# A change to a kernel

A Trainium2 kernel in raw Bass. Each change is traced through the code before it is run; then its result is given, and at the end why.

## The inputs

From the reference program:

~~~python
kernel_name = 'mk_perceiver_d2_seqx_r2_13f1aa'
~~~

The reference program's inputs, by name, type and shape:

~~~text
x: float32 [16, 64, 512]
ctx_1024: float32 [16, 1601, 512]
mask_Bx1xSxS2_bk1: bool [16, 1, 64, 1601]
L0_xattn_w_sim: float32 [1536]
L0_xattn_b_sim: float32 [1]
L0_xattn_W_qv: float32 [2048, 512]
L0_xattn_b_qv: float32 [512]
L0_attn_Wq: float32 [512, 512]
L0_attn_bq: float32 [512]
L0_attn_Wk: float32 [512, 512]
L0_attn_bk: float32 [512]
L0_attn_Wv: float32 [512, 512]
L0_attn_bv: float32 [512]
L0_attn_Wo: float32 [512, 512]
L0_attn_bo: float32 [512]
L0_ffn_router_w: float32 [512, 8]
L0_ffn_router_b: float32 [8]
L0_ffn_routed_w1: float32 [8, 512, 256]
L0_ffn_routed_w3: float32 [8, 512, 256]
L0_ffn_routed_w2: float32 [8, 256, 512]
L0_ffn_shared_w1: float32 [2, 512, 256]
L0_ffn_shared_w3: float32 [2, 512, 256]
L0_ffn_shared_w2: float32 [2, 256, 512]
L1_xattn_Wq: float32 [512, 512]
L1_xattn_bq: float32 [512]
L1_xattn_Wk: float32 [512, 512]
L1_xattn_bk: float32 [512]
L1_xattn_Wv: float32 [512, 512]
L1_xattn_bv: float32 [512]
L1_xattn_Wo: float32 [512, 512]
L1_xattn_bo: float32 [512]
L1_attn_Wq: float32 [512, 512]
L1_attn_Wk: float32 [512, 512]
L1_attn_Wv: float32 [512, 512]
L1_attn_lq1: float32 [16]
L1_attn_lq2: float32 [16]
L1_attn_lk1: float32 [16]
L1_attn_lk2: float32 [16]
L1_attn_Wo: float32 [512, 512]
L1_attn_bo: float32 [512]
L1_attn_ln1_g: float32 [512]
L1_attn_ln1_b: float32 [512]
L1_attn_ln2_g: float32 [512]
L1_attn_ln2_b: float32 [512]
L1_attn_W1: float32 [2048, 512]
L1_attn_b1: float32 [2048]
L1_attn_W2: float32 [512, 2048]
L1_attn_b2: float32 [512]
L1_ffn_w1: float32 [2048, 512]
L1_ffn_conv_w: float32 [2048, 1, 3]
L1_ffn_conv_b: float32 [2048]
L1_ffn_w2: float32 [512, 2048]
~~~

## The kernel

This version passes the check below. Parts that the changes do not touch are left out, as marked.

~~~python
from contextlib import ExitStack
import concourse.bass as bass
from concourse import mybir
ALU = mybir.AluOpType
ACT = mybir.ActivationFunctionType
AX = mybir.AxisListType
F32 = mybir.dt.float32
F32R = mybir.dt.float32r
BF16 = mybir.dt.bfloat16
U8 = mybir.dt.uint8
I8 = mybir.dt.int8
U32 = mybir.dt.uint32
P = 128
# ... lines 14 to 16 left out
TOKENS = BATCH * SEQ
TILES = TOKENS // P
# ... lines 19 to 22 left out
class Space:
    def __init__(self, nc, ctx, stage, side="left"):
        self.nc, self.ctx, self.stage, self.side = nc, ctx, stage, side
    def sb(self, name, shape, dt=F32):
        return self.ctx.enter_context(self.nc.sbuf_tensor(f"{self.stage}_{name}", shape, dt, side=self.side))
    def ps(self, name, shape, dt=F32):
        return self.ctx.enter_context(self.nc.psum_tensor(f"{self.stage}_{name}", shape, dt))
# ... lines 30 to 34 left out
def tile_of(buf, t):
    if isinstance(buf, Halves):
        h, t = divmod(t, TILES // HALVES)
        return buf.halves[h][:, :, t * P:(t + 1) * P]
    return buf[:, :, t * P:(t + 1) * P]
# ... lines 40 to 52 left out
def split_hi(nc, hi, x):
    return nc.scalar.activation(hi, x, ACT.Copy)
def split_lo(nc, lo, x, hi):
    return nc.vector.tensor_tensor(lo, x, hi.bitcast(F32), ALU.subtract)
# ... lines 57 to 59 left out
    for number, after in zip(free, free[1:] + [None]):
# ... lines 61 to 64 left out
def norm_stage(nc, stage, x_sb, xn, ident, gamma=None, beta=None, y=None, yT=None, hi=None, lo=None,
               prefetch=None, clear=False):
    with ExitStack() as ctx:
# ... lines 68 to 80 left out
        turned = s.ps("turned", [P, 4, D])
        affine_loaded, var_ready, sd_ready = s.sem("affine_loaded"), s.sem("var_ready"), s.sem("sd_ready")
        chain, normed, mid, shift_ready = s.sem("chain"), s.sem("normed"), s.sem("mid"), s.sem("shift_ready")
        turned_ready, hi_ready, lo_ready = s.sem("turned_ready"), s.sem("hi_ready"), s.sem("lo_ready")
# ... lines 85 to 162 left out
class TileNorm:
    def __init__(self, nc, ctx, stage, x, ident, hi, lo, y, groups, gamma=None, beta=None, kept=None, affine=None, turned=None, side="left"):
        s = Space(nc, ctx, stage, side)
        self.nc, self.x, self.ident, self.hi, self.lo, self.y = nc, x, ident, hi, lo, y
# ... lines 167 to 173 left out
        self.turned = turned if turned is not None else s.ps("turned", [P, 4, D])
        self.chain, self.var_ready, self.sd_ready, self.mid = (s.sem(n) for n in ("chain", "var_ready", "sd_ready", "mid"))
        self.normed, self.turned_ready, self.hi_ready, self.lo_ready = (
            s.sem(n) for n in ("normed", "turned_ready", "hi_ready", "lo_ready"))
# ... lines 178 to 196 left out
        last = v.tensor_scalar(self.ve[:, 0, t0:t1], self.mv[:, t0:t1, 1], EPS, None, ALU.add)
# ... lines 198 to 234 left out
    def low(self, dve, t):
        dve.wait_ge(self.hi_ready, t + 1)
        split_lo(self.nc, tile_of(self.lo, t), self.bank(t).rearrange("p (k c) -> p k c", k=KC),
                 tile_of(self.hi, t)).then_inc(self.lo_ready, 1)
# ... lines 239 to 244 left out
    def high(self, act, t):
        act.wait_ge(self.turned_ready, t + 1)
        split_hi(self.nc, tile_of(self.hi, t), self.bank(t).rearrange("p (k c) -> p k c", k=KC)).then_inc(self.hi_ready, 1)
    def turn(self, pe, t):
        banks = self.turned.shape[1]
        pe.wait_ge(self.normed, t + 1)
        if t >= banks:
            pe.wait_ge(self.lo_ready, t - banks + 1)
        for k in range(KC):
            last = pe.transpose(self.bank(t)[:, k * P:(k + 1) * P], self.y[:, t % self.ring, k * P:(k + 1) * P], self.ident[:])
        last.then_inc(self.turned_ready, 1)
GROUP = 512
GROUPS = 4
GROUP_W = [GROUP] * 3 + [KEYS - 3 * GROUP]
KT = -(-KEYS // P)
# ... lines 260 to 316 left out
def bidaf_scores_stage(nc, hcwT, ident, loads, hq, neg_max, hc, w1_sb, w1_loaded, sc, prefetch):
    with ExitStack() as ctx:
# ... lines 319 to 325 left out
        nm = s.sb("nm", [P, 1])
# ... lines 327 to 330 left out
        S = s.ps("S", [P, GROUPS, 512])
        turned = s.ps("turned", [P, 3, 512])
        hqp = s.ps("hqp", [P, 512])
        q_staged, scored, max_ready, exp_done = s.sem("q_staged"), s.sem("scored"), s.sem("max_ready"), s.sem("exp_done")
        unit_turned, kept_act, kept_dve = s.sem("unit_turned"), s.sem("kept_act"), s.sem("kept_dve")
        summed, hq_stored, chain = s.sem("summed"), s.sem("hq_stored"), s.sem("chain")
# ... lines 337 to 369 left out
        with nc.Block() as block:
            @block.sync
            def _(sp):
                for t in range(TILES):
                    if t + 1 < TILES:
# ... lines 375 to 377 left out
                        for g in range(GROUPS):
                            sp.wait_ge(summed, GROUPS * t + g + 1)
# ... lines 380 to 386 left out
            def _(pe):
# ... lines 388 to 398 left out
                def scores(t, g):
                    if g == 0:
                        pe.wait_ge(q_staged, t + 1)
                        wait_after(pe, exp_done, GROUPS * t)
                    js = slice(g * GROUP, g * GROUP + GROUP_W[g])
                    pe.wait_ge(loads.cols_loaded[g], 16 * t + 16)
                    for n in range(*BUNCH[g]):
                        wait_kept(pe, t, n)
                    for k in range(KC):
                        for b in range(2):
                            last = pe.matmul(S[64 * b:64 * b + 64, g, 0:GROUP_W[g]], q[:, k, 64 * b:64 * b + 64], (cols0, cols1)[b][:, k, js],
                                             start=(k == 0), stop=(k == KC - 1))
                    last.then_inc(scored, 1)
                def turn_weights(t, g):
                    n0, n1 = BUNCH[g]
                    u = FIRST_BUNCH + g
                    pe.wait_ge(exp_done, GROUPS * t + g + 1)
# ... lines 416 to 420 left out
                def weigh(t, g):
# ... lines 422 to 429 left out
                    last.then_inc(summed, 1)
# ... lines 431 to 448 left out
            def _(dve):
# ... lines 450 to 462 left out
                for t in range(TILES):
                    keep_odd(t, *BUNCH[0])
                    for g in range(GROUPS):
# ... lines 466 to 468 left out
                        last = nc.vector.reduce_max(mx[:, g:g + 1], S[:, g, 0:GROUP_W[g]], AX.X)
                    last.then_inc(chain, 1)
                    dve.wait_ge(chain, CHAIN * t + 1)
                    nc.vector.tensor_reduce(nm[:], mx[:], AX.X, ALU.max, negate=True).then_inc(max_ready, 1)
# ... lines 473 to 475 left out
                    dve.wait_ge(max_ready, t + 1)
                    nc.vector.tensor_copy(neg_max[:, t:t + 1], nm[:]).then_inc(chain, 1)
                    dve.wait_ge(exp_done, GROUPS * t + GROUPS)
                    nc.vector.reduce_sum(rsum[:], rs[:], AX.X).then_inc(chain, 1)
# ... lines 480 to 488 left out
                    nc.vector.reduce_sum(sc[:, t:t + 1], hcw1[:], AX.X).then_inc(chain, 1)
                    dve.wait_ge(chain, CHAIN * t + 5)
                    dve.wait_ge(summed, GROUPS * t + GROUPS)
                    nc.vector.tensor_scalar(hq[:, t * D:(t + 1) * D], hqp[:], rinv[:], None, ALU.mult).then_inc(hq_stored, 1)
            @block.scalar
            def _(act):
# ... lines 495 to 497 left out
                for t in range(TILES):
# ... lines 499 to 501 left out
                    act.wait_ge(max_ready, t + 1)
                    for g in range(GROUPS):
                        js = slice(g * GROUP, g * GROUP + GROUP_W[g])
                        nc.scalar.activation(a[:, js], S[:, g, 0:GROUP_W[g]], ACT.Exp, bias=nm[:, 0:1],
                                             accum_out=rs[:, g:g + 1]).then_inc(exp_done, 1)
# ... lines 507 to 511 left out
def bidaf_merge_stage(nc, x_sb, hc, hq, neg_max, sc, ident, b_sim, W, bias, w_raw, w_loaded, norm, Wq):
    FC = 4 * KC
    HC_PART, HQ_PART, HH_PART, HB_PART = range(4)
    with ExitStack() as ctx:
# ... lines 516 to 521 left out
        bias_sb, bsim_sb = s.sb("bias", [P, D]), s.sb("bsim", [P, 1])
# ... lines 523 to 527 left out
        turned = s.ps("turned", [P, 4, 512])
        out = s.ps("out", [P, 2, 512])
        bar = s.ps("bar", [P, 512])
        norm.turned = s.ps("small", [P, 1, 512])
# ... lines 532 to 535 left out
        m_ready, m_turned, max_sub, exp_done, e_ready, batt_turned = (s.sem(n) for n in
            ("m_ready", "m_turned", "max_sub", "exp_done", "e_ready", "batt_turned"))
# ... lines 538 to 546 left out
        with nc.Block() as block:
            @block.sync
            def _(sp):
                sp.dma_start(bsim_sb[:], rows_of(b_sim, P)).then_inc(small_loaded, 16)
                sp.dma_start(bias_sb[:], rows_of(bias, P)).then_inc(small_loaded, 16)
# ... lines 552 to 567 left out
            def _(dve):
# ... lines 569 to 573 left out
                def low(t, c):
                    dve.wait_ge(f_hi_ready[c], t + 1)
                    nc.vector.tensor_tensor(part(f_lo, t, c), turned_part(c), part(f_hi, t, c).bitcast(F32), ALU.subtract)\
                        .then_inc(f_lo_ready[c], 1)
                def w_low(c):
                    dve.wait_ge(w_hi_ready, c + 1)
                    split_lo(nc, w_lo[:, 4 * c:4 * c + 4, :], raw(c), w_hi[:, 4 * c:4 * c + 4, :]).then_inc(w_lo_ready, 1)
# ... lines 581 to 599 left out
                link(nc.vector.tensor_tensor(m[:], sc[:], neg_max[:], ALU.subtract))
# ... lines 601 to 608 left out
                link(nc.vector.tensor_reduce(mm[:], mT[:].rearrange("t (b i) -> t b i", b=2), AX.X, ALU.max))
# ... lines 610 to 614 left out
                dve.wait_ge(exp_done, 1)
                link(nc.vector.reduce_sum(es[:], eT[:].rearrange("t (b i) -> t b i", b=2), AX.X))
# ... lines 617 to 659 left out
            def _(act):
                def w_high(c):
                    act.wait_ge((w_loaded if c < 2 else more_loaded)[c % 2], 16)
                    split_hi(nc, w_hi[:, 4 * c:4 * c + 4, :], raw(c)).then_inc(w_hi_ready, 1)
                def high(t, c):
                    if t >= 2:
                        act.wait_ge(out_ready, t - 1)
                    act.wait_ge(f_turned[c], t + 1)
                    split_hi(nc, part(f_hi, t, c), turned_part(c)).then_inc(f_hi_ready[c], 1)
# ... lines 669 to 673 left out
                nc.scalar.activation(eT[:], mT[:], ACT.Exp).then_inc(exp_done, 1)
# ... lines 675 to 701 left out
                def turn(t, c):
                    if c == HH_PART:
                        pe.wait_ge(hh_ready, t + 1)
                    if c == HB_PART:
                        pe.wait_ge(hb_ready, t + 1)
                    if t:
                        pe.wait_ge(f_hi_ready[c], t)
                        pe.wait_ge(f_lo_ready[c], t)
                    src = (hc[:, t, :], hq[:, t * D:(t + 1) * D], hh[:, t % 2, :], hb[:, t % 2, :])[c]
                    for k in range(KC):
                        last = pe.transpose(turned[:, c, k * P:(k + 1) * P], src[:, k * P:(k + 1) * P], ident[:])
                    last.then_inc(f_turned[c], 1)
# ... lines 714 to 765 left out
def context_layers(nc, x_sb, ident, ctx_rows, ctx_cols, w_sim, b_sim, W, bias, Wq, bq, Wk, bk, Wv, bv, Wo, bo,
                   late, experts):
    with ExitStack() as held:
        r = Space(nc, held, "attn0", "right")
        with ExitStack() as ctx:
# ... lines 771 to 773 left out
            neg_max, sc = s.sb("neg_max", [P, TILES]), s.sb("sc", [P, TILES])
# ... lines 775 to 778 left out
            with ExitStack() as inner:
# ... lines 780 to 789 left out
                bidaf_scores_stage(nc, hcwT, ident, loads, hq, neg_max, hc, w1_sb, w1_loaded, sc, load_first)
            a_hi, a_lo = Halves(r.sb("a_hi0", [P, KC, HALF], F32R)), Halves(r.sb("a_lo0", [P, KC, HALF], F32R))
            norm = TileNorm(nc, held, "n1", x_sb, ident, a_hi, a_lo, w_raw[:, 1], TOKEN_GROUPS, turned=(), side="right")
            bidaf_merge_stage(nc, x_sb, hc, hq, neg_max, sc, ident, b_sim, W, bias, w_raw, w_loaded, norm, Wq)
# ... lines 794 to 796 left out
            qT, kT, v = r.sb("qT", [P, KC, TOKENS]), r.sb("kT", [P, KC, TOKENS]), r.sb("v", [P, TILES, D])
            project_stage(nc, "pj0", a_hi, a_lo, [(FEATURES, Wq, bq, D**-0.5, qT), (FEATURES, Wk, bk, 1.0, kT),
                                                 (TOKENWISE, Wv, bv, 1.0, v)], weights=(w_raw, w_hi, w_lo), loaded=True, norm=norm, ahead=Wo, clear=True)
        start = ExpertStart(nc, late, x_sb, ident, *experts)
        causal_attention_stage(nc, qT, kT, v, ident, a_hi, a_lo, start.load)
# ... lines 802 to 804 left out
def project_stage(nc, stage, a_hi, a_lo, jobs, prefetch=None, weights=None, first=None, loaded=False, norm=None, feeds=None,
                  ahead=None, warm=None, clear=False, following=None):
    N = len(jobs)
    UNITS = 8
    pieces = 0 if first is not None else KC
    with ExitStack() as ctx:
# ... lines 811 to 816 left out
        norm_turned = s.ps("turned", [P, 4, D]) if norm is not None or feeds is not None else None
# ... lines 818 to 820 left out
        out_ps = s.ps("out", [P, 4, 512])
# ... lines 822 to 842 left out
        with nc.Block() as block:
            @block.sync
            def _(sp):
                for k in range(0 if loaded else pieces):
                    sp.dma_start(raw[:, 0, k, :], jobs[0][1][k * P:(k + 1) * P, :]).then_inc(first_loaded[k], 16)
                for j, (kind, W, bias, scale, out) in enumerate(jobs):
                    if bias is not None:
                        if kind == FEATURES:
                            with nc.allow_non_contiguous_dma(reason="512 values, once"):
                                sp.dma_start(bias_col[:, j, :], bias.rearrange("(k p) -> p k", p=P)).then_inc(bias_loaded, 16)
                        else:
                            sp.dma_start(bias_row[:, j, :], rows_of(bias, P)).then_inc(bias_loaded, 16)
# ... lines 855 to 864 left out
            def _(act):
                def take(j):
# ... lines 867 to 869 left out
                    split_hi(nc, w_hi[:, j % 2, :, :], raw[:, j % 2, :, :]).then_inc(w_hi_ready, 1)
                def keep(j, u):
                    kind, W, bias, scale, out = jobs[j]
                    act.wait_ge(produced, UNITS * j + u + 1)
                    m, h = unit(j, u)
                    nc.scalar.activation(out[:, m, h * HALF:(h + 1) * HALF], out_ps[:, u % 4, :], ACT.Identity,
                                         bias=bias_scaled[:, j, m:m + 1] if biased[j] else 0.0,
                                         scale=scale).then_inc(stored_act, 1)
                for k in range(pieces):
                    if not loaded:
                        act.wait_ge(first_loaded[k], 16)
                    split_hi(nc, w_hi[:, 0, k, :], raw[:, 0, k, :]).then_inc(w_hi_ready, 1)
# ... lines 882 to 925 left out
            def _(dve):
                for k in range(pieces):
                    dve.wait_ge(w_hi_ready, k + 1)
                    split_lo(nc, w_lo[:, 0, k, :], raw[:, 0, k, :], w_hi[:, 0, k, :]).then_inc(w_lo_ready, 1)
                if n_bias:
                    dve.wait_ge(bias_loaded, 16 * n_bias)
                    for j, (kind, W, bias, scale, out) in enumerate(jobs):
# ... lines 933 to 937 left out
                def take(j):
                    dve.wait_ge(w_hi_ready, pieces + j)
                    split_lo(nc, w_lo[:, j % 2, :, :], raw[:, j % 2, :, :], w_hi[:, j % 2, :, :]).then_inc(w_lo_ready, 1)
# ... lines 941 to 951 left out
                for j, (kind, W, bias, scale, out) in enumerate(jobs):
# ... lines 953 to 974 left out
            def _(pool):
# ... lines 976 to 978 left out
                for j, (kind, W, bias, scale, out) in enumerate(jobs):
# ... lines 980 to 984 left out
            def _(pe):
                for j, (kind, W, bias, scale, out) in enumerate(jobs):
                    if j:
                        pe.wait_ge(w_lo_ready, pieces + j)
                    for u in range(UNITS):
# ... lines 990 to 996 left out
                        if norm is not None and j == 0 and u == 4:
                            pe.wait_ge(norm.lo_ready, TILES)
                        for k in range(KC):
                            if j == 0 and u == 0 and pieces:
                                pe.wait_ge(w_lo_ready, k + 1)
                            if kind == FEATURES:
                                m, h = unit(j, u)
                                ws = slice(m * P, (m + 1) * P)
                                last = product(pe, out_ps[:, u % 4, :], high_of(j)[:, k, ws], low_of(j)[:, k, ws],
                                               half_of(a_hi, k, h), half_of(a_lo, k, h), k == 0, k == KC - 1)
                            else:
                                last = product(pe, out_ps[:, u % 4, :], tile_of(a_hi, u)[:, k, :], tile_of(a_lo, u)[:, k, :],
                                               high_of(j)[:, k, :], low_of(j)[:, k, :], k == 0, k == KC - 1)
                        last.then_inc(produced, 1)
                        if norm is not None and j == 0 and u in (1, 2):
                            norm.turn(pe, 2 * u + 2)
                            norm.turn(pe, 2 * u + 3)
                        if feeds is not None and u in (5, 6):
                            feeds.turn(pe, 2 * u - 10)
# ... lines 1016 to 1034 stand in the diff
                prefetch(sp)
            @block.gpsimd
            def _(pool):
                nc.gpsimd.memset(causal[:], 0.0).then_inc(mask_steps, 1)
                pool.wait_ge(mask_steps, 1)
                nc.gpsimd.affine_select(out=causal[:], in_=causal[:], compare_op=ALU.is_ge, fill=NEVER, base=0,
                                        pattern=[[-1, P]], channel_multiplier=1).then_inc(mask_steps, 1)
                pool.wait_ge(mask_steps, 2)
                nc.gpsimd.memset(causal[SEQ:P, 0:SEQ], NEVER).then_inc(mask_steps, 1)
# ... lines 1044 to 1112 stand in the diff
    sp.dma_start(raw13[:, 0, :, :], w1[e].rearrange("(k p) h -> p k h", p=P)).then_inc(w13_loaded, 16)
    sp.dma_start(raw13[:, 1, :, :], w3[e].rearrange("(k p) h -> p k h", p=P)).then_inc(w13_loaded, 16)
    if between is not None:
        between(sp)
    sp.dma_start(raw2[:], w2[e].rearrange("(k p) n -> p k n", p=P)).then_inc(w2_loaded, 16)
class ExpertStart:
    def __init__(self, nc, ctx, x_sb, ident, router_w, router_b, w1, w3, w2):
        s = Space(nc, ctx, "moe")
        self.nc, self.router_w, self.router_b, self.routed = nc, router_w, router_b, (w1, w3, w2)
        self.a_hi, self.a_lo = s.sb("a_hi", [P, KC, TOKENS], F32R), s.sb("a_lo", [P, KC, TOKENS], F32R)
        self.raw13, self.raw2 = s.sb("raw13", [P, 2, KC, HID]), s.sb("raw2", [P, HC, D])
        self.w13_hi, self.w13_lo = s.sb("w13_hi", [P, 2, KC, HID], F32R), s.sb("w13_lo", [P, 2, KC, HID], F32R)
        self.router_raw, self.router_bias = s.sb("router", [P, KC, EXPERTS]), s.sb("router_bias", [EXPERTS, 1])
        self.r_hi, self.r_lo = s.sb("r_hi", [P, KC, P], F32R), s.sb("r_lo", [P, KC, P], F32R)
        y = s.sb("xn", [P, 3, D])
        self.router_loaded, self.w13_loaded, self.w2_loaded = s.sem("router_loaded"), s.sem("w13_loaded"), s.sem("w2_loaded")
# ... lines 1129 to 1138 left out
    def scalar(self, act):
        act.wait_ge(self.r_cleared, 2)
        split_hi(self.nc, self.r_hi[:, :, 0:EXPERTS], self.router_raw[:]).then_inc(self.r_hi_ready, 1)
        for j in range(2):
            split_hi(self.nc, self.w13_hi[:, j], self.raw13[:, j]).then_inc(self.w13_hi_ready, 1)
    def vector(self, dve):
# ... lines 1145 to 1147 left out
        split_lo(self.nc, self.r_lo[:, :, 0:EXPERTS], self.router_raw[:], self.r_hi[:, :, 0:EXPERTS])
        for i in range(4):
            j, ks = i // 2, slice(2 * (i % 2), 2 * (i % 2) + 2)
            dve.wait_ge(self.w13_hi_ready, j + 1)
            split_lo(self.nc, self.w13_lo[:, j, ks], self.raw13[:, j, ks], self.w13_hi[:, j, ks]).then_inc(self.w13_lo_ready, 1)
def experts_stage(nc, x_sb, ident, start, routed, shared, cross):
    N = EXPERTS + SHARED
    UNITS = HALVES * HC
    LAST = N - 1
    with ExitStack() as ctx:
# ... lines 1158 to 1174 left out
        H = s.ps("H", [P, 2, 2, 512])
        O = s.ps("O", [P, 4, 512])
        norm.turned, feeds.turned = O[:, 1:4, :], O
# ... lines 1178 to 1185 left out
        with nc.Block() as block:
# ... lines 1187 to 1202 left out
            def _(act):
                def split13(n):
                    act.wait_ge(w13_loaded, 32 * n + 32)
                    act.wait_ge(h_produced, UNITS * n)
                    for j in range(2):
                        split_hi(nc, w13_hi[:, j], raw13[:, j]).then_inc(w13_hi_ready, 1)
                def split2(n):
                    act.wait_ge(w2_loaded, 16 * n + 16)
                    wait_after(act, o_produced, TILES * n)
                    split_hi(nc, w2_hi[:], raw2[:]).then_inc(w2_hi_ready, 1)
# ... lines 1213 to 1215 left out
                def high(n, u):
                    act.wait_ge(h32_ready, UNITS * n + u + 1)
                    split_hi(nc, hidden(h_hi, u), h32[:, u % 2, :]).then_inc(h_hi_ready, 1)
                def logits(h):
                    act.wait_ge(l_ready, h + 1)
                    nc.scalar.activation(lT[:, h * HALF:(h + 1) * HALF], O[0:EXPERTS, 0, :], ACT.Identity, bias=start.router_bias[:, 0:1])\
# ... lines 1222 to 1248 left out
                nc.scalar.activation(e1[:], diff[:], ACT.Exp).then_inc(e1_ready, 1)
# ... lines 1250 to 1274 left out
            def _(dve):
# ... lines 1276 to 1280 left out
                def split13(n, i):
                    dve.wait_ge(w13_hi_ready, 2 * n + i // 2 + 1)
                    j, ks = i // 2, slice(2 * (i % 2), 2 * (i % 2) + 2)
                    split_lo(nc, w13_lo[:, j, ks], raw13[:, j, ks], w13_hi[:, j, ks]).then_inc(w13_lo_ready, 1)
                def split2(n):
                    dve.wait_ge(w2_hi_ready, n + 1)
                    split_lo(nc, w2_lo[:], raw2[:], w2_hi[:]).then_inc(w2_lo_ready, 1)
# ... lines 1288 to 1295 left out
                def low(n, u):
                    dve.wait_ge(h_hi_ready, UNITS * n + u + 1)
                    split_lo(nc, hidden(h_lo, u), h32[:, u % 2, :], hidden(h_hi, u)).then_inc(h_lo_ready, 1)
# ... lines 1299 to 1386 left out
            def _(pe):
# ... lines 1388 to 1431 left out
                pe.wait_ge(norm.lo_ready, TILES)
# ... lines 1433 to 1453 left out
                for m in range(HC):
                    for t in range(4, TILES):
                        pe.wait_ge(feeds.lo_ready, t - 3)
# ... lines 1457 to 1462 left out
HG = P // HEAD
GR = HEADS // HG
KG = 402
KP = 4 * KG
# ... lines 1467 to 1469 left out
class CrossLoads:
    def __init__(self, nc, ctx, x_sb, ident, x_kept, ctx_cols, mask, Wq, Wk, bk, Wv, bv):
        s = Space(nc, ctx, "cl", "right")
        self.nc, self.ctx, self.ident = nc, ctx, ident
# ... lines 1474 to 1498 left out
    def open_operands(self, ctx):
        s = Space(self.nc, ctx, "xa")
        self.c_hi, self.c_lo = s.sb("c_hi", [P, KC, KP], F32R), s.sb("c_lo", [P, KC, KP], F32R)
        self.wv_hi, self.wv_lo = s.sb("wv_hi", [P, KC, D], F32R), s.sb("wv_lo", [P, KC, D], F32R)
        self.wk_hi, self.wk_lo = s.sb("wk_hi", [P, KC, D], F32R), s.sb("wk_lo", [P, KC, D], F32R)
    def query_high(self, act):
        act.wait_ge(self.wq_loaded, 16)
        split_hi(self.nc, self.wq_hi[:], self.wq_raw).then_inc(self.wq_hi_ready, 1)
    def query_low(self, dve):
        dve.wait_ge(self.wq_hi_ready, 1)
        split_lo(self.nc, self.wq_lo[:], self.wq_raw, self.wq_hi[:])
    def weight_highs(self, act):
        for i, hi in enumerate((self.wk_hi, self.wv_hi)):
            split_hi(self.nc, hi[:], self.w_raw[:, i]).then_inc(self.w_hi_ready, 1)
    def weight_lows(self, dve):
        for i, (hi, lo) in enumerate(((self.wk_hi, self.wk_lo), (self.wv_hi, self.wv_lo))):
            dve.wait_ge(self.w_hi_ready, i + 1)
            split_lo(self.nc, lo[:], self.w_raw[:, i], hi[:]).then_inc(self.w_lo_ready, 1)
    def first_highs(self, act):
        for k in range(KC):
            act.wait_ge(self.raw_loaded[0][k], 16)
            split_hi(self.nc, self.c_hi[:, k, 0:KG], self.raw(0, k)).then_inc(self.c_hi_ready, 1)
    def first_lows(self, dve):
        for k in range(KC):
            dve.wait_ge(self.c_hi_ready, k + 1)
            split_lo(self.nc, self.c_lo[:, k, 0:KG], self.raw(0, k), self.c_hi[:, k, 0:KG]).then_inc(self.c_lo_ready, 1)
# ... lines 1525 to 1551 left out
def cross_attention_stage(nc, loads, qoT, ident, Wo, pieces):
# ... lines 1553 to 1557 left out
    with ExitStack() as ctx:
# ... lines 1559 to 1562 left out
        c_hi, c_lo = loads.c_hi, loads.c_lo
        kT = s.sb("kT", [P, 2, 2, KG])
        m = s.sb("m", [P, KP])
        pr = s.sb("pr", [P, HG, KP])
        pT = s.sb("pT", [P, KT, 2 * P])
        wo_raw, wo_loaded, wo_hi_ready = s.sb("wo_raw", [P, KC, D]), s.sem("wo_loaded"), s.sem("wo_hi_ready")
        mx, nm, rs, ri = s.sb("mx", [P, HG, 4]), s.sb("nm", [P, HG]), s.sb("rs", [P, HG]), s.sb("ri", [P, HG])
        S = s.ps("S", [P, HG, 512])
        J = s.ps("J", [P, 2, 512])
        T = s.ps("T", [P, 2, 512])
        cleared, x_loaded, m_ready = (s.sem(n) for n in ("cleared", "x_loaded", "m_ready"))
        c_hi_ready, c_lo_ready = loads.c_hi_ready, loads.c_lo_ready
        k_made, v_made, k_stored, v_stored, masked, max_ready, exp_done, inv_ready, scaled = (s.sem(n) for n in (
            "k_made", "v_made", "k_stored", "v_stored", "masked", "max_ready", "exp_done", "inv_ready", "scaled"))
        scored = [s.sem(f"scored{r}") for r in range(HG)]
        turned, t_act, t_dve, o_made, o_stored = (s.sem(n) for n in ("turned", "t_act", "t_dve", "o_made", "o_stored"))
# ... lines 1579 to 1594 left out
        TURNED_IN = (T[:, 0], S[:, 0], S[:, 1], S[:, 2], S[:, 3], T[:, 1], T[:, 0])
        def value_slot(b, n):
            return (KT * b + n) % VS
        with nc.Block() as block:
# ... lines 1599 to 1622 left out
            def _(act):
                def high(b, j, k):
                    act.wait_ge(raw_loaded[j % 2][k], 16 * (2 * b + j // 2 + 1))
                    if b and k == 0:
                        act.wait_ge(k_made, key_count(b - 1, 1, j, 1))
                    split_hi(nc, c_hi[:, k, j * KG:j * KG + group_keys(j)], raw(j, k)).then_inc(c_hi_ready, 1)
# ... lines 1629 to 1631 left out
                def keep_key(b, u, j, s):
                    act.wait_ge(k_made, key_count(b, u, j, s))
                    if step(b, u, j) >= 2 and s == 0:
                        act.wait_ge(masked, HG * (step(b, u, j) - 1))
                    nc.scalar.activation(kT[:, s, j % 2, :], J[:, bank(b, ("k", u, j, s)), 0:KG], ACT.Identity,
                                         bias=bk_sb[:, 2 * u + s:2 * u + s + 1]).then_inc(k_stored, 1)
                def high_out(k):
# ... lines 1639 to 1641 left out
                    split_hi(nc, wv_hi[:, k, :], wo_raw[:, k, :]).then_inc(wo_hi_ready, 1)
                def widen_mask(b):
                    act.wait_ge(mask_loaded, 32 * b + 32)
                    wait_after(act, masked, HG * 8 * b)
                    nc.scalar.activation(m[:, 0:KEYS], m8, ACT.Copy, scale=MASKED).then_inc(m_ready, 1)
                def exp(b, u, r):
                    act.wait_ge(max_ready, HG * (2 * b + u) + r + 1)
                    nc.scalar.activation(pr[:, r, :], pr[:, r, :], ACT.Exp, bias=nm[:, r:r + 1],
                                         accum_out=rs[:, r:r + 1]).then_inc(exp_done, 1)
                def copy_turned(b, g, i):
                    act.wait_ge(turned, turn_count(b, g, i))
                    if i == 0:
                        wait_after(act, o_made, GR * b + g)
                    n0, n1 = T_GROUPS[i]
                    r = rows(n1 - 1)
                    nc.scalar.activation(pT[0:r, n0:n1, :], TURNED_IN[i][0:r, 0:(n1 - n0) * 2 * P].rearrange("p (n c) -> p n c", c=2 * P),
                                         ACT.Copy).then_inc(t_act, 1)
                def keep_result(b, g):
                    act.wait_ge(o_made, GR * b + g + 1)
                    nc.scalar.activation(qoT[:, g, b * SEQ:(b + 1) * SEQ], T[:, 1, 0:SEQ], ACT.Copy).then_inc(o_stored, 1)
# ... lines 1662 to 1665 left out
                for b in range(BATCH):
                    old = b - 1
                    keep_key(b, 0, 0, 0)
                    if b:
                        exp(old, 1, 0)
                    keep_key(b, 0, 0, 1)
                    if b:
                        exp(old, 1, 1)
                    keep_key(b, 0, 1, 0)
                    if b:
                        exp(old, 1, 2)
                    keep_key(b, 0, 1, 1)
                    if b:
                        exp(old, 1, 3)
                        for i in range(0, TG, 2):
                            copy_turned(old, 2, i)
# ... lines 1682 to 1720 left out
            def _(dve):
                def low(b, j, k):
                    dve.wait_ge(c_hi_ready, low_count(b, j, k))
                    js = slice(j * KG, j * KG + group_keys(j))
                    split_lo(nc, c_lo[:, k, js], raw(j, k), c_hi[:, k, js]).then_inc(c_lo_ready, 1)
# ... lines 1726 to 1731 left out
                def mask_scores(b, u, j, r):
                    dve.wait_ge(scored[r], 2 * step(b, u, j) + 2)
                    ks = slice(KG * j, KG * (j + 1))
                    nc.vector.tensor_tensor_reduce(out=pr[:, r, ks], in0=S[:, r, 0:KG], in1=m[:, ks], scale=1.0, scalar=NEVER,
                                                   op0=ALU.add, op1=ALU.max, accum_out=mx[:, r, j:j + 1]).then_inc(masked, 1)
# ... lines 1737 to 1744 left out
                def last_masks(b, u):
                    for r in range(HG):
                        mask_scores(b, u, 3, r)
                        dve.wait_ge(masked, HG * step(b, u, 3) + r + 1)
                        nc.vector.tensor_reduce(nm[:, r:r + 1], mx[:, r, :], AX.X, ALU.max, negate=True).then_inc(max_ready, 1)
                def normalise(b, u, r):
                    n = HG * (2 * b + u) + r + 1
                    dve.wait_ge(exp_done, n)
                    nc.vector.reciprocal(ri[:, r:r + 1], rs[:, r:r + 1]).then_inc(inv_ready, 1)
                    dve.wait_ge(inv_ready, n)
                    nc.vector.tensor_scalar(pr[:, r, :], pr[:, r, :], ri[:, r:r + 1], None, ALU.mult).then_inc(scaled, 1)
# ... lines 1756 to 1759 left out
                def copy_turned(b, g, i):
                    dve.wait_ge(turned, turn_count(b, g, i))
                    if i == 1:
                        wait_after(dve, o_made, GR * b + g)
                    n0, n1 = T_GROUPS[i]
                    nc.vector.tensor_copy(pT[:, n0:n1, :], TURNED_IN[i].rearrange("p (n c) -> p n c", c=2 * P)).then_inc(t_dve, 1)
# ... lines 1766 to 1825 left out
            def _(pe):
# ... lines 1827 to 1858 left out
                def scores(b, u, j):
                    wait_after(pe, masked, HG * step(b, u, j))
                    if j == 0 and 2 * b + u:
                        for i in (3, 4):
                            copy_wait(pe, *divmod(GR * b + 2 * u - 1, GR), i)
                    pe.wait_ge(k_stored, key_count(b, u, j, 1))
                    for r in range(HG):
                        hs = slice(HEAD * r, HEAD * (r + 1))
                        for s in range(2):
                            pe.matmul(S[SEQ * s:SEQ * (s + 1), r, 0:KG], qoT[hs, 2 * u + s, b * SEQ:(b + 1) * SEQ], kT[hs, s, j % 2, :],
                                      start=True, stop=True).then_inc(scored[r], 1)
                def turn(b, g):
                    pe.wait_ge(scaled, 2 * (GR * b + g) + 2)
                    for i, (n0, n1) in enumerate(T_GROUPS):
                        if i == 0 and GR * b + g:
                            copy_wait(pe, *divmod(GR * b + g - 1, GR), TG - 1)
                        if i == 1 and g % 2 == 0:
                            pe.wait_ge(masked, HG * (step(b, g // 2, 3) + 1))
                        if i in (1, 2, 3, 4) and g % 2:
                            copy_wait(pe, b, g - 1, i)
                        if i == 5 and GR * b + g:
                            pe.wait_ge(o_stored, GR * b + g)
                        if i == 6:
                            copy_wait(pe, b, g, 0)
                        for n in range(n0, n1):
                            r = rows(n)
                            for a in range(2):
                                last = pe.transpose(TURNED_IN[i][0:r, (2 * (n - n0) + a) * P:(2 * (n - n0) + a + 1) * P],
                                                    pr[:, 2 * (g % 2) + a, n * P:n * P + r], ident[:])
                        last.then_inc(turned, 1)
                def result(b, g):
                    if g == 0:
                        pe.wait_ge(v_stored, KT * b + KT)
                    copy_wait(pe, b, g, TG - 2)
                    for i, (n0, n1) in enumerate(T_GROUPS):
                        copy_wait(pe, b, g, i)
                        for n in range(n0, n1):
                            r = rows(n)
                            for h in range(HG):
                                s, t = h // 2, h % 2
                                at = HEAD * (2 * HG * (g // 2) + HG * s + 2 * (g % 2) + t)
                                last = pe.matmul(T[HEAD * h:HEAD * (h + 1), 1, 0:SEQ], v[0:r, value_slot(b, n), at:at + HEAD],
                                                 pT[0:r, n, P * t + SEQ * s:P * t + SEQ * (s + 1)], start=(n == 0), stop=(n == KT - 1))
                    last.then_inc(o_made, 1)
# ... lines 1903 to 1956 left out
QH, QD = 32, 16
# ... lines 1958 to 1965 left out
class DiffInputs:
# ... lines 1967 to 2002 left out
    def spare(self):
        room = self.V[:].rearrange("p x d -> p (x d)")
        W = KC * D
# ... lines 2006 to 2013 left out
    def result(self):
        room = self.K[:].rearrange("p s x j -> p (s x j)").bitcast(F32R)
        return tuple(half.rearrange("p (k t) -> p k t", k=KC) for half in (room[:, 0:KC * TOKENS], room[:, KC * TOKENS:2 * KC * TOKENS]))
# ... lines 2017 to 2022 left out
def cross_out_stage(nc, x_sb, c, oT, wo_hi, wo_lo, bo, gamma, beta, weights, scales, later, ins, ident):
    JOBS = len(weights)
    OUT = 4
    with ExitStack() as ctx:
# ... lines 2027 to 2037 left out
        R = s.ps("R", [P, OUT, 512])
# ... lines 2039 to 2239 left out
def differential_stage(nc, ins, ident, x_sb, c, Wo, gamma, beta, W1, b1, W2):
    N = 4 * SETS * 2
# ... lines 2242 to 2245 left out
    with ExitStack() as ctx:
        s = Space(nc, ctx, "df")
        with ExitStack() as gone:
            d = Space(nc, gone, "df")
            sc, e = d.sb("sc", [P, 2, N, QH]), d.sb("e", [P, 2, N, QH])
# ... lines 2251 to 2269 left out
        S = s.ps("S", [P, 2, 2, 512])
        T = s.ps("T", [P, 2, 512])
# ... lines 2272 to 2287 left out
        R = (T[:, 0], T[:, 1], O[:])
# ... lines 2289 to 2303 left out
        with nc.Block() as block:
# ... lines 2305 to 2338 left out
            def _(pe):
                def scores(w):
                    r, quarter = w // QUARTERS, w % QUARTERS
                    if quarter == 0:
                        pe.wait_ge(ins.q_loaded[r], 16)
                    pe.wait_ge(ins.k_loaded[quarter], 16 * ins.K_DMAS * (r + 1))
                    if w >= 2:
                        pe.wait_ge(clamped, w - 1)
                    for g in range(SETS):
                        for c in range(COLS):
                            x = ins.group(r, quarter, c, g)
                            for h in range(2):
                                hs = slice(64 * h, 64 * h + 64)
                                last = pe.matmul(S[QH * c:QH * (c + 1), w % 2, h, g * P:(g + 1) * P], ins.Q[hs, x, :],
                                                 ins.K[hs, :, ins.group(0, quarter, c, g), :], start=True, stop=True)
                    last.then_inc(scored, 1)
                def turn(w):
                    pe.wait_ge(att_ready, w + 1)
                    if w:
                        pe.wait_ge(b_act, 4 * w)
                    for n in range(BLOCKS):
                        last = pe.transpose(T[:, n // 4, (n % 4) * P:(n % 4 + 1) * P],
                                            att[:, w % 2, 4 * n:4 * n + 4, :].rearrange("p s j -> p (s j)"), ident[:])
                    last.then_inc(turned, 1)
# ... lines 2363 to 2485 left out
            def _(act):
                def exp(w):
                    act.wait_ge(shifted, w + 1)
                    if w >= 2:
                        act.wait_ge(att_ready, w - 1)
                    nc.scalar.activation(e[:, w % 2], sc[:, w % 2], ACT.Exp).then_inc(exp_done, 1)
# ... lines 2492 to 2520 left out
                def high(r):
                    act.wait_ge(o_turned, r + 1)
                    for c in range(COLS):
                        split_hi(nc, feature_rows(o_hi, r, c), turned_rows(c)).then_inc(hi_ready, 1)
# ... lines 2525 to 2597 left out
            def _(dve):
# ... lines 2599 to 2603 left out
                def front(w):
                    dve.wait_ge(scored, w + 1)
                    flat = S[:, w % 2].rearrange("p h (n j) -> p (h n) j", j=QH)
                    link(nc.vector.tensor_scalar(pos[:], flat, 0.0, FLT_MAX, ALU.max, ALU.min))
                    if w >= 2:
                        dve.wait_ge(exp_done, w - 1)
                    now = sc[:, w % 2]
                    nc.vector.scalar_tensor_tensor(out=now, in0=flat, scalar=0.0, in1=pos[:], op0=ALU.min, op1=ALU.add).then_inc(clamped, 1)
                    dve.wait_ge(clamped, w + 1)
                    link(nc.vector.tensor_reduce(mx[:], now, AX.X, ALU.max))
                    link(nc.vector.tensor_scalar(mx[:], mx[:], -FLT_MAX, None, ALU.max))
                    nc.vector.scalar_tensor_tensor(out=now, in0=now, scalar=-FLT_MAX, in1=mx[:][:, :, None].to_broadcast([P, N, QH]),
                                                   op0=ALU.max, op1=ALU.subtract).then_inc(shifted, 1)
# ... lines 2617 to 2631 left out
                def low(r):
                    for c in range(COLS):
                        dve.wait_ge(hi_ready, COLS * r + c + 1)
                        split_lo(nc, feature_rows(o_lo, r, c), turned_rows(c), feature_rows(o_hi, r, c)).then_inc(lo_ready, 1)
# ... lines 2636 to 2768 left out
def quantise_stage(nc, xn, ident, raw1, raw2, w1_loaded, w2_loaded, w1q, xqT, dq1_row, mean_w2, scale_w2):
# ... lines 2770 to 2772 left out
    with ExitStack() as ctx:
# ... lines 2774 to 2784 left out
        R = s.ps("R", [P, 2, 512])
        X = s.ps("X", [P, 2, 1024], BF16)
# ... lines 2787 to 2949 left out
def token_scale_stage(nc, mx, ident, mean_w2, s2_row, dq2):
    with ExitStack() as ctx:
# ... lines 2952 to 2954 left out
        T, R = s.ps("T", [P, 2, 512]), s.ps("R", [P, 2, 512])
        turned, chain, ones_ready, diag_ready, row_made = (s.sem(n) for n in ("turned", "chain", "ones_ready", "diag_ready", "row_made"))
# ... lines 2957 to 3076 left out
        ident = s.sb("ident", [P, P])
# ... lines 3078 to 3129 left out
~~~

## The check

Each version is built for the chip and then run in the instruction-level simulator with its race detector on. The run must end, and the outputs must be finite and agree with the reference within bounds. A version can fail by a data race, a semaphore race, a deadlock, NaN or inf, wrong values, a read of memory that it has not written, or a refusal by the build. The simulator fills memory that was never written with NaN and refuses most reads of bytes that still belong to an earlier tile.

## Change 1, to the kernel above

~~~diff
--- before.py
+++ after.py
@@ -1016,19 +1016,20 @@
                             feeds.turn(pe, 2 * u - 9)
 def causal_attention_stage(nc, qT, kT, v, ident, c_hi, c_lo, prefetch):
     NEVER = -1e30
+    AHEAD, RING = 3, 4
     with ExitStack() as ctx:
         s = Space(nc, ctx, "ca")
         causal = s.sb("causal", [P, P])
-        sc = s.sb("sc", [P, 2, P])
-        pr = s.sb("pr", [P, 2, P])
-        pT = s.sb("pT", [P, 2, P])
+        sc, pr, pT = (s.sb(n, [P, RING, P]) for n in ("sc", "pr", "pT"))
         nm, rs, ri = s.sb("nm", [P, TILES]), s.sb("rs", [P, TILES]), s.sb("ri", [P, TILES])
-        S = s.ps("S", [P, 2, 512])
+        S = s.ps("S", [P, AHEAD, 512])
         T = s.ps("T", [P, 2, 512])
-        C = s.ps("C", [P, 2, 512])
+        C = s.ps("C", [P, 3, 512])
         (mask_steps, scored, masked, max_ready, exp_done, inv_ready, scaled, turned, pT_ready, summed, hi_ready,
          lo_ready) = (s.sem(n) for n in ("mask_steps", "scored", "masked", "max_ready", "exp_done", "inv_ready", "scaled",
                                          "turned", "pT_ready", "summed", "hi_ready", "lo_ready"))
+        def rows_of_tile(t):
+            return C[:, t % 3, :].rearrange("p (k c) -> p k c", c=P)
         with nc.Block() as block:
             @block.sync
             def _(sp):
@@ -1044,69 +1045,89 @@
             @block.tensor
             def _(pe):
                 def scores(t):
-                    if t >= 2:
-                        pe.wait_ge(masked, t - 1)
+                    if t >= AHEAD:
+                        pe.wait_ge(masked, t - AHEAD + 1)
                     for k in range(KC):
-                        last = pe.matmul(S[:, t % 2, 0:P], qT[:, k, t * P:(t + 1) * P], kT[:, k, t * P:(t + 1) * P],
+                        last = pe.matmul(S[:, t % AHEAD, 0:P], qT[:, k, t * P:(t + 1) * P], kT[:, k, t * P:(t + 1) * P],
                                          start=(k == 0), stop=(k == KC - 1))
                     last.then_inc(scored, 1)
-                scores(0)
-                for t in range(TILES):
-                    if t + 1 < TILES:
-                        scores(t + 1)
+                def turn(t):
                     pe.wait_ge(scaled, t + 1)
                     if t >= 2:
                         pe.wait_ge(pT_ready, t - 1)
-                    pe.transpose(T[:, t % 2, 0:P], pr[:, t % 2, :], ident[:]).then_inc(turned, 1)
+                    pe.transpose(T[:, t % 2, 0:P], pr[:, t % RING, :], ident[:]).then_inc(turned, 1)
+                def result(t):
                     pe.wait_ge(pT_ready, t + 1)
-                    if t >= 2:
-                        pe.wait_ge(hi_ready, t - 1)
-                        pe.wait_ge(lo_ready, t - 1)
+                    if t >= 3:
+                        pe.wait_ge(lo_ready, t - 2)
                     for m in range(KC):
-                        last = pe.matmul(C[:, t % 2, m * P:(m + 1) * P], v[:, t, m * P:(m + 1) * P], pT[:, t % 2, :],
+                        last = pe.matmul(C[:, t % 3, m * P:(m + 1) * P], v[:, t, m * P:(m + 1) * P], pT[:, t % RING, :],
                                          start=True, stop=True)
                     last.then_inc(summed, 1)
+                for t in range(AHEAD):
+                    scores(t)
+                for t in range(TILES):
+                    turn(t)
+                    if t + AHEAD < TILES:
+                        scores(t + AHEAD)
+                    if t:
+                        result(t - 1)
+                result(TILES - 1)
             @block.vector
             def _(dve):
                 dve.wait_ge(mask_steps, 3)
                 def front(t):
                     dve.wait_ge(scored, t + 1)
-                    if t >= 2:
-                        dve.wait_ge(exp_done, t - 1)
-                    nc.vector.tensor_tensor(sc[:, t % 2, :], S[:, t % 2, 0:P], causal[:], ALU.add).then_inc(masked, 1)
+                    if t >= RING:
+                        dve.wait_ge(exp_done, t - RING + 1)
+                    nc.vector.tensor_tensor(sc[:, t % RING, :], S[:, t % AHEAD, 0:P], causal[:], ALU.add).then_inc(masked, 1)
                     dve.wait_ge(masked, t + 1)
-                    nc.vector.tensor_reduce(nm[:, t:t + 1], sc[:, t % 2, :], AX.X, ALU.max, negate=True).then_inc(max_ready, 1)
-                def back(t):
+                    nc.vector.tensor_reduce(nm[:, t:t + 1], sc[:, t % RING, :], AX.X, ALU.max, negate=True).then_inc(max_ready, 1)
+                def normalise(t):
                     dve.wait_ge(exp_done, t + 1)
                     nc.vector.reciprocal(ri[:, t:t + 1], rs[:, t:t + 1]).then_inc(inv_ready, 1)
                     dve.wait_ge(inv_ready, t + 1)
-                    nc.vector.tensor_scalar(pr[:, t % 2, :], pr[:, t % 2, :], ri[:, t:t + 1], None, ALU.mult).then_inc(scaled, 1)
+                    nc.vector.tensor_scalar(pr[:, t % RING, :], pr[:, t % RING, :], ri[:, t:t + 1], None, ALU.mult).then_inc(scaled, 1)
+                def copy_turned(t):
                     dve.wait_ge(turned, t + 1)
+                    if t >= RING:
+                        dve.wait_ge(summed, t - RING + 1)
+                    nc.vector.tensor_copy(pT[:, t % RING, :], T[:, t % 2, 0:P]).then_inc(pT_ready, 1)
+                def low(t):
+                    dve.wait_ge(hi_ready, t + 1)
+                    split_lo(nc, tile_of(c_lo, t), rows_of_tile(t), tile_of(c_hi, t)).then_inc(lo_ready, 1)
+                for t in range(AHEAD):
+                    front(t)
+                for t in range(TILES):
+                    normalise(t)
+                    if t + AHEAD < TILES:
+                        front(t + AHEAD)
+                    if t:
+                        copy_turned(t - 1)
                     if t >= 2:
-                        dve.wait_ge(summed, t - 1)
-                    nc.vector.tensor_copy(pT[:, t % 2, :], T[:, t % 2, 0:P]).then_inc(pT_ready, 1)
-                    dve.wait_ge(hi_ready, t + 1)
-                    split_lo(nc, tile_of(c_lo, t), C[:, t % 2, :].rearrange("p (k c) -> p k c", c=P),
-                             tile_of(c_hi, t)).then_inc(lo_ready, 1)
-                front(0)
-                for t in range(TILES):
-                    if t + 1 < TILES:
-                        front(t + 1)
-                    back(t)
+                        low(t - 2)
+                copy_turned(TILES - 1)
+                low(TILES - 2)
+                low(TILES - 1)
             @block.scalar
             def _(act):
-                def front(t):
+                def exp(t):
                     act.wait_ge(max_ready, t + 1)
-                    if t >= 2:
-                        act.wait_ge(turned, t - 1)
-                    nc.scalar.activation(pr[:, t % 2, :], sc[:, t % 2, :], ACT.Exp, bias=nm[:, t:t + 1],
+                    if t >= RING:
+                        act.wait_ge(turned, t - RING + 1)
+                    nc.scalar.activation(pr[:, t % RING, :], sc[:, t % RING, :], ACT.Exp, bias=nm[:, t:t + 1],
                                          accum_out=rs[:, t:t + 1]).then_inc(exp_done, 1)
-                front(0)
+                def high(t):
+                    act.wait_ge(summed, t + 1)
+                    split_hi(nc, tile_of(c_hi, t), rows_of_tile(t)).then_inc(hi_ready, 1)
+                for t in range(AHEAD):
+                    exp(t)
                 for t in range(TILES):
-                    if t + 1 < TILES:
-                        front(t + 1)
-                    act.wait_ge(summed, t + 1)
-                    split_hi(nc, tile_of(c_hi, t), C[:, t % 2, :].rearrange("p (k c) -> p k c", c=P)).then_inc(hi_ready, 1)
+                    if t + AHEAD < TILES:
+                        exp(t + AHEAD)
+                    if t:
+                        high(t - 1)
+                high(TILES - 1)
 EXPERTS, SHARED, HID = 8, 2, 256
 HC = HID // P
 def load_expert(sp, raw13, raw2, w13_loaded, w2_loaded, e, w1, w3, w2, between=None):
~~~

### Trace

**Step 1. Hunks in the diff's order.**
- Hunk 1 sets `AHEAD, RING = 3, 4`. `sc`, `pr` and `pT` grow from 2 to 4 slots of `[P, P]` fp32, `S` grows from 2 to 3 banks, `C` grows from 2 to 3, and `T` stays at 2. A helper `rows_of_tile(t)` views `C[:, t % 3, :]`.
- Hunk 2, tensor queue: `scores`, `turn` and `result` are separated. Three scores are issued first, and each trip then issues turn(t), scores(t+3), result(t-1). The `hi_ready` wait before writing `C` disappears.
- Hunk 2, vector queue: `back` is split into `normalise`, `copy_turned` and `low`, issued at t, t-1 and t-2.
- Hunk 2, scalar queue: `exp` runs three tiles ahead and `high` one behind.

**Step 2. PSUM space.** `S` takes 3 banks, `T` 2 and `C` 3, which is 8 banks of 2 KiB, exactly the whole of a partition. Does anything else hold a bank then? `norm` lives in `held` but was built with `turned=()`. While it is alive, `project_stage` takes `turned` `[P, 4, D]` and `out` `[P, 4, 512]`, already 8 banks with D = 512, so nothing older than that stage can hold one. `ExpertStart` is built afterwards and outlives this stage. `experts_stage` takes `H` (4 banks) and `O` (4 banks) while it is alive and assigns `norm.turned` and `feeds.turned` from `O`, so `ExpertStart` holds none either. Eight fit.

**Step 3. SBUF space.** Each of the three buffers grows from 1024 to 2048 bytes per partition, 3 KiB in all. Some of the tensors live here are in left-out lines, so the total cannot be formed. The growth is small, and the printed lines show no refusal.

**Step 4. `S` banks.** TILES is 8, since the TOKENWISE job has 8 units, each with `tile_of(a_hi, u)`. scores(0..2) write banks 0, 1, 2 with no wait. scores(3) writes bank 0 after `pe.wait_ge(masked, t - AHEAD + 1)`, which is masked >= 1, so the add of tile 0 has read it. scores(7) writes bank 1 after masked >= 5, and tile 4 was its last user. `tensor_tensor` is the only reader of `S`. The vector side waits scored >= t+1, and that increment sits on the last matmul. Each group holds its bank alone, with `start=(k == 0)`, as the Trainium skill's PSUM page requires for an accumulation group.

**Step 5. `sc` slots.** front(4) overwrites slot 0 after exp_done >= 1, so exp(0) has read it. The `tensor_reduce` of tile 0 had also finished, because exp(0) waited max_ready >= 1. front(7) reuses slot 3 after exp_done >= 4. Inside `front`, the reduce follows `dve.wait_ge(masked, t + 1)`, so the same-queue read after write has its semaphore.

**Step 6. `pr` slots.** exp(4) writes slot 0 after turned >= 1. transpose(0) waited scaled >= 1, so the in-place `tensor_scalar` of tile 0 is also behind that. exp(7) waits turned >= 4. `normalise` waits exp_done >= t+1 before reading `rs` and `pr`, and inv_ready >= t+1 before reading `ri`. The columns of `nm`, `rs` and `ri` are separate for every tile.

**Step 7. `T` and `pT`.** turn(2) writes `T` bank 0 after pT_ready >= 1, meaning copy 0 has completed; turn(7) waits for 6, which covers tile 5. copy_turned(4) overwrites `pT` slot 0 after summed >= 1; copy_turned(7) waits summed >= 4, covering result(3). result(t) waits pT_ready >= t+1 before reading its slot. `T` keeps modulus 2 in both its writer and its reader, and `sc`, `pr` and `pT` use `% RING` everywhere.

**Step 8. `C` without the `hi_ready` wait.** Can result(3) overwrite bank 0 while the scalar engine still reads it? It waits lo_ready >= 1. low(0) waited `dve.wait_ge(self...` is not the form here; the line is `dve.wait_ge(hi_ready, t + 1)`, hence hi_ready >= 1, and that increment fires when the scalar read completes. The removed wait is therefore implied through the vector queue. result(7) writes bank 1 after lo_ready >= 5, covering tile 4. The same line keeps high(t) and low(t) from reading one bank together, which that PSUM page calls a collision even for two readers. The four matmuls in a bank each use `start=True`; clearing the bits does no harm, because none of them accumulates.

**Step 9. First trips, for deadlock.**
- Vector issues front 0, 1, 2; scores 0..2 need nothing. Scalar issues exp 0, 1, 2.
- Trip 0: normalise(0) gives scaled 1. PE does turn(0), then scores(3) on masked 1. Vector front(3) gets scored 4. Scalar does exp(3).
- Trip 1: normalise(1), then PE turn(1) and scores(4) on masked 2. front(4) needs scored 5 and exp_done 1. copy_turned(0) needs turned 1 and gives pT_ready 1, which frees result(0). Scalar exp(4) needs max_ready 5 and turned 1; high(0) needs summed 1.
- Trip 2: PE turn(2) needs scaled 3 and pT_ready 1, scores(5) needs masked 3, front(5) gets scored 6, copy_turned(1) gets turned 2, and low(0) needs hi_ready 1, given by the scalar's trip 1.

**Step 10. A middle trip and the tail.** At vector trip 5, low(3) needs high(3). That is in scalar trip 4, behind exp(7), which needs max_ready 8 from front(7) in vector trip 4 and turned 4. high(3) needs summed 4 from PE trip 4, whose result(3) waits pT_ready 4 (copy 3, vector trip 4) and lo_ready 1 (low 0, vector trip 2). All of these precede trip 5's low. At the end, PE trip 7 does turn(7) on scaled 8 and pT_ready 6, then result(6) on pT_ready 7 and lo_ready 4. copy_turned(7) gets turned 8, and low(6) gets hi_ready 7. result(7) needs pT_ready 8 and lo_ready 6, which low(5) gave in vector trip 7. high(7) and low(7) follow. No wait points at a later instruction in a cycle.

**Step 11. Counts and semaphores.** `normalise`, `copy_turned`, `low`, `exp`, `high`, `turn` and `result` each run for 0..7 exactly once, as do `front` and `scores`: 3 up front and 5 in the loop. Each semaphore has one incrementing queue, and each except `mask_steps` rises by 1 in tile order, so a threshold names one tile.

**Step 12. Operands.** Each vector instruction has at most one PSUM input: `S` with `causal`, or `C` with `c_hi`. `T` is read by a vector copy into SBUF. The Pool queue still touches only `causal`, and `mask_steps` >= 3 still precedes the first front. `rows_of_tile` uses the same rearrangement as the removed lines and is defined before the block. Matmul outputs stay within one bank: 128 columns in `S`, four pieces of 128 in `C`.

**Step 13. Weighing.** No unordered access, cycle or illegal operand was found. The riskiest new access is result(t) rewriting `C[:, t % 3]` with only `lo_ready` awaited; it is closed by `dve.wait_ge(hi_ready, t + 1)` in `low`. The residual risk is SBUF space in lines left out. The forecast is a pass.

Verdict before the run: it passes the check (chance of passing: 92 in 100).

### Result

The version passed the check. It also gave the right result on a Trainium2 chip.

## Why change 1 passed

A near version failed with a data race:

~~~text
PsumBankConflict: PSUM bank conflict (core 0): DVE READ(ca_S) and the earlier PE WRITE(ca_S) both use PSUM bank 0, partitions 0-31, and nothing orders them: the earlier instruction is PE instruction #1872 and engine DVE is only synchronized with PE instructions through #1862.
Prior Instruction I-3982 :  PE Matmult out=[dt.float32@ca_S_set+384:[[1024, 128], [1, 128]]] in=[dt.float32@attn0_kT_set+1408:[[4096, 128], [1, 128]], dt.float32@attn0_qT_set+1408:[[4096, 128], [1, 128]]] start_tensor_calc=False stop_tensor_calc=False tile_size=(128, 128) tile_position=(0, 0) 
[cut]
~~~

From that version to this one (the hunks that bear on the fault; one other is left out):

~~~diff
--- before.py
+++ after.py
@@ -1017,5 +1017,5 @@
 def causal_attention_stage(nc, qT, kT, v, ident, c_hi, c_lo, prefetch):
     NEVER = -1e30
-    AHEAD, FIRST, RING = 3, 4, 4
+    AHEAD, RING = 3, 4
     with ExitStack() as ctx:
         s = Space(nc, ctx, "ca")
@@ -1023,12 +1023,12 @@
         sc, pr, pT = (s.sb(n, [P, RING, P]) for n in ("sc", "pr", "pT"))
         nm, rs, ri = s.sb("nm", [P, TILES]), s.sb("rs", [P, TILES]), s.sb("ri", [P, TILES])
-        S = s.ps("S", [P, TILES, P])
-        T = s.ps("T", [P, TILES, P])
-        C = s.ps("C", [P, 4, 512])
+        S = s.ps("S", [P, AHEAD, 512])
+        T = s.ps("T", [P, 2, 512])
+        C = s.ps("C", [P, 3, 512])
         (mask_steps, scored, masked, max_ready, exp_done, inv_ready, scaled, turned, pT_ready, summed, hi_ready,
          lo_ready) = (s.sem(n) for n in ("mask_steps", "scored", "masked", "max_ready", "exp_done", "inv_ready", "scaled",
                                          "turned", "pT_ready", "summed", "hi_ready", "lo_ready"))
         def rows_of_tile(t):
-            return C[:, t % 4, :].rearrange("p (k c) -> p k c", c=P)
+            return C[:, t % 3, :].rearrange("p (k c) -> p k c", c=P)
         with nc.Block() as block:
             @block.sync
@@ -1046,25 +1046,29 @@
             def _(pe):
                 def scores(t):
+                    if t >= AHEAD:
+                        pe.wait_ge(masked, t - AHEAD + 1)
                     for k in range(KC):
-                        last = pe.matmul(S[:, t, :], qT[:, k, t * P:(t + 1) * P], kT[:, k, t * P:(t + 1) * P],
+                        last = pe.matmul(S[:, t % AHEAD, 0:P], qT[:, k, t * P:(t + 1) * P], kT[:, k, t * P:(t + 1) * P],
                                          start=(k == 0), stop=(k == KC - 1))
                     last.then_inc(scored, 1)
                 def turn(t):
                     pe.wait_ge(scaled, t + 1)
-                    pe.transpose(T[:, t, :], pr[:, t % RING, :], ident[:]).then_inc(turned, 1)
+                    if t >= 2:
+                        pe.wait_ge(pT_ready, t - 1)
+                    pe.transpose(T[:, t % 2, 0:P], pr[:, t % RING, :], ident[:]).then_inc(turned, 1)
                 def result(t):
                     pe.wait_ge(pT_ready, t + 1)
-                    if t >= 4:
-                        pe.wait_ge(lo_ready, t - 3)
+                    if t >= 3:
+                        pe.wait_ge(lo_ready, t - 2)
                     for m in range(KC):
-                        last = pe.matmul(C[:, t % 4, m * P:(m + 1) * P], v[:, t, m * P:(m + 1) * P], pT[:, t % RING, :],
+                        last = pe.matmul(C[:, t % 3, m * P:(m + 1) * P], v[:, t, m * P:(m + 1) * P], pT[:, t % RING, :],
                                          start=True, stop=True)
                     last.then_inc(summed, 1)
-                for t in range(FIRST):
+                for t in range(AHEAD):
                     scores(t)
                 for t in range(TILES):
                     turn(t)
-                    if t + FIRST < TILES:
-                        scores(t + FIRST)
+                    if t + AHEAD < TILES:
+                        scores(t + AHEAD)
                     if t:
                         result(t - 1)
@@ -1077,5 +1081,5 @@
                     if t >= RING:
                         dve.wait_ge(exp_done, t - RING + 1)
-                    nc.vector.tensor_tensor(sc[:, t % RING, :], S[:, t, :], causal[:], ALU.add).then_inc(masked, 1)
+                    nc.vector.tensor_tensor(sc[:, t % RING, :], S[:, t % AHEAD, 0:P], causal[:], ALU.add).then_inc(masked, 1)
                     dve.wait_ge(masked, t + 1)
                     nc.vector.tensor_reduce(nm[:, t:t + 1], sc[:, t % RING, :], AX.X, ALU.max, negate=True).then_inc(max_ready, 1)
~~~

The easiest place to break was `S`, which the tensor queue fills ahead of the vector queue. Here each of the three slots has its own bank, `S = s.ps("S", [P, AHEAD, 512])`, and the only reuse is held by `pe.wait_ge(masked, t - AHEAD + 1)`: scores(3) enters bank 0 only after masked reaches 1.

The near version had `S[:, t, :]` in `[P, TILES, P]`: 512 bytes a tile, so tiles 0 to 3 shared one 2 KiB bank. It issued scores(0..3) without a `masked` wait. The message's write at `ca_S_set+384` is tile 3; its `1408` is 1024 + 384, the k = 1 matmul. With one instruction per matmul, #1862 lies ten earlier, at tile 0's last matmul, which is what `scored` 1 covers. The reader is therefore likely front(0)'s `tensor_tensor`. It reads other columns, yet the PSUM page calls any two engines on one bank and quadrant at once a collision; the message names bank 0, partitions 0-31. That rule, from page and message alike, decides the case.

In `C`, `pe.wait_ge(lo_ready, t - 2)` suffices because `low` first does `dve.wait_ge(hi_ready, t + 1)`, so both readers are done. `T` has a bank for each of its two slots, reused after `pT_ready`.

The trace in hindsight. The forecast was right. Step 4 decided it for `S`; steps 7 and 8 closed `T` and `C`. Step 10 is false in "result(7) needs pT_ready 8 and lo_ready 6, which low(5) gave in vector trip 7": `pe.wait_ge(lo_ready, t - 2)` gives 5 for t = 7, reached by low(4) in vector trip 6. Step 8 has the right 5, and the absence of a cycle still holds. Step 3 rested on left-out lines for the SBUF total; the pass settles that it fits. Step 2's eight-bank count is also borne out by the build.

To carry over. When a change lets matmuls run further ahead of their vector reader, work out which 2 KiB bank each slot occupies and find the wait that orders every new write before or after each vector read of that bank in the same quadrant, not only of the same columns.
